# A change to a kernel

A Trainium2 kernel in raw Bass. Each change is traced through the code before it is run; then its result is given, and at the end why.

## The inputs

From the reference program:

~~~python
kernel_name = 'mk_adaln_ffn_d1_seqx_r4_560e10'
~~~

The reference program's inputs, by name, type and shape:

~~~text
x: float32 [16, 256, 256]
condB_zX: float32 [16]
condB_zY: float32 [16]
condB_zR: float32 [16]
L0_ffn_ln1_w: float32 [256]
L0_ffn_ln1_b: float32 [256]
L0_ffn_in_proj_w: float32 [768, 256]
L0_ffn_in_proj_b: float32 [768]
L0_ffn_out_proj_w: float32 [256, 256]
L0_ffn_out_proj_b: float32 [256]
L0_ffn_ln2_w: float32 [256]
L0_ffn_ln2_b: float32 [256]
L0_ffn_router_w: float32 [8, 256]
L0_ffn_w1: float32 [8, 256, 512]
L0_ffn_w2: float32 [8, 512, 256]
~~~

## The kernel

This version passes the check below. Parts that the changes do not touch are left out, as marked.

~~~python
from contextlib import ExitStack
import concourse.bass as bass
from concourse import mybir
P = 128
F32 = mybir.dt.float32
F32R = mybir.dt.float32r
BF16 = mybir.dt.bfloat16
I32 = mybir.dt.int32
U32 = mybir.dt.uint32
ALU = mybir.AluOpType
ACT = mybir.ActivationFunctionType
AX = mybir.AxisListType.X
EPS = 1e-5
def adaln_moe_block(nc, x, zX, zY, zR, ln1_w, ln1_b, in_w, in_b, out_w, out_b, ln2_w, ln2_b,
                    router_w, w1, w2, out):
    S, B, H = x.shape
    NH, D = 16, H // 16
    E, _, F = w1.shape
    HC, FC = H // P, F // P
    G = B // P * S
    FEW = 4
    ORDER = [(c, p) for a, b in ((0, FEW), (FEW, S)) for c in range(B // P) for p in range(a, b)]
    AGAIN = S + FEW
    KV = S + 2 * FEW
    ENDS = (5, 9, 13, 18, 23, 27, G)
    GROUPS = [range(a, b) for a, b in zip((0,) + ENDS, ENDS)]
    NG = len(GROUPS)
    GMAX = max(len(r) for r in GROUPS)
    FIRST = [0] + [2 * e - (E - 1) for e in ENDS[:-1]] + [2 * G + E - 1]
    ALL = FIRST[NG]
    TMAX = max(b - a for a, b in zip(FIRST, FIRST[1:]))
    CAP = G * P + 2 * P
    ROW = H + 1 + E
    RING = 10
    NX = 6
    NY = 4
    SCALE = float(D) ** -0.5
    DU = 8
    AHEAD = 4
    TP = 4
    NPV = 3
    ctx = ExitStack()
    with ctx:
        def sb(name, shape, dt=F32):
            return ctx.enter_context(nc.sbuf_tensor(name, shape, dt))
        def psum(name):
            return ctx.enter_context(nc.psum_tensor(name, [P, 512], F32))
        def sem(name):
            return ctx.enter_context(nc.semaphore(name))
        def pair(name):
            return [sem(f"{name}{i}") for i in range(2)]
        xs_d = nc.dram_tensor("xs_d", [E * (CAP + P), ROW], F32).ap()
# ... lines 53 to 101 left out
        odd = sb("odd", [P, GMAX * E])
        sums = sb("sums", [P, (GMAX + 1) * E])
        slot_row = sb("slot_row", [P, 2, G], U32)
        pre_row = sb("pre_row", [P, E], U32)
        tab = sb("tab", [P, ALL], I32)
        iota_i = tab[:, 0:TMAX + 3 * E + 1]
        tabr = sb("tabr", [P, ALL], I32)
        tabw_1 = sb("tabw_1", [P, 2 * (ALL // 2 + 1)], I32)
        tabw = tabw_1[:, 1:ALL + 1]
        passed = sb("passed", [P, 44])
        apart = tt[:, 1, 0:(TMAX + E - 1) // E, :].rearrange("p a b -> p (a b)").bitcast(I32)
        live = sb("live", [P, TMAX])
        xin = sb("xin", [P, NX, ROW])
        zrow = xp[:, :, :].rearrange("p i h -> p (i h)")[:, 0:ROW]
        y = sb("y", [P, NY, H])
        xT = sb("xT", [P, HC * P])
        hm_hmT = sb("hm_hmT", [P, 2 * F])
        hm, hmT = hm_hmT[:, 0:F], hm_hmT[:, F:2 * F]
        b_tr, b_qk, b_v, b_at, b_x, b_h, b_t, b_y = [psum(n) for n in
            ("b_tr", "b_qk", "b_v", "b_at", "b_x", "b_h", "b_t", "b_y")]
        names = """const_ready params_in z_in win_in bias_in wT_ready wT_sb wr_sb bias_split bias_lo_in alpha_ready
            w1_in w2_in
            sums_ready scaled du_ready stats1 stats2 rstd1 rstd2 xhat1 xhat2 hT_ready hT_sb h2T_ready h2T_sb
            qkv_ready qk_sb v_sb sc_ready exp_ready pv_piece pv_used aT_sb o_ready x1_ready lg_ready lg_sb
            rt_sub rt_exp rt_m rt_cum rt_cum_sb slots_ready tab_ready pre_ready
            x_tr xT_sb h_ready gelu_done hT2_ready hmT_sb y_ready y_sb pre_done
            dve_chain pool_chain""".split()
        s = {n: sem(n) for n in names}
        x_in, y_added = pair("x_in"), pair("y_added")
        x1_added = [sem(f"x1_added{i}") for i in range(4)]
        xin_in = [sem(f"xin_in{i}") for i in range(NX)]
        scattered = [sem(f"scattered{i}") for i in range(NG)]
        NCOPY = 4
        copied = [sem(f"copied{i}") for i in range(NCOPY)]
        wraw = kv[:, 0:8, :]
        wrraw = kv[0:E, 16, :]
        braw = kv[0:1, 17:21, :]
        blo = pv_prod[0:1, 0, :].bitcast(F32R)
        NPIECE = [p // TP + 1 for c, p in ORDER]
        PIECES = [sum(NPIECE[:g]) for g in range(G + 1)]
        NPLACES = 2 + S // TP
        ROUTE = {GROUPS[r][-1] + 4: r for r in range(NG - 1)}
        PER = 2
        SCATTER = {}
        for g, r in ROUTE.items():
            for i, step in enumerate(GROUPS[r]):
                SCATTER[g + 2 + i // PER, i % PER] = step
        PREFIX = (G - AHEAD - 1, G - AHEAD, G - 2, G - 1)
        PLACES = {0: (), 1: (0,), 2: (0, 1), 3: (0, 1, 2), 4: (0, 0, 1, 2)}
        WANT = [0] * 13 + [2] * 7 + [1] * 2 + [2] * 10 + [1] * 3
        def group_of(j):
            return [r for r in range(NG) if j >= FIRST[r]][-1]
        def scattered_by(r):
            return max([g for (g, n), step in SCATTER.items() if step == GROUPS[r][-1]] + [G + 3 if r == NG - 1 else 0])
        SLOTS = {(g, n): [] for g in range(-AHEAD, G + 3) for n in range(NPLACES)}
        at = -1
        for g in range(G + 3):
            for n in PLACES[WANT[g]]:
                if scattered_by(group_of(max(at + 3, 0))) < g:
                    SLOTS[g, n].append(at)
                    at += 1
        LEFT = range(at, ALL)
        TAIL = FIRST[NG - 1]
        def projected_late(g):
            return g > AGAIN
        W1_FROM = 1
        W2_FROM = 3
        def runs(g0, n):
            out, g = [], g0
            while g < g0 + n:
                k = min(g0 + n - g, RING - g % RING)
                out.append((g, g % RING, k))
                g += k
            return out
        def done_in(g):
            return [j for n in range(NPLACES) for j in SLOTS.get((g, n), ()) if j >= 1]
        def added_to(j):
            return y_added[j % 2], 16 * (j // 2 + 1)
        def half_of(g):
            return ORDER[g]
        def keys_at(g, t):
            c, _ = ORDER[g]
            return S + t if c and t < 2 * FEW else t
        def values_at(g, t):
            return KV + keys_at(g, t)
        block = ctx.enter_context(nc.Block())
        @block.sync
        def _(sp):
            def col(a):
                return a.rearrange("(k p) -> p k", p=P)
            for i, a in enumerate((zX, zY, zR)):
                sp.dma_start(z[:, i, :], a.rearrange("(o n) -> o n", o=1).to_broadcast([P, S])).then_inc(s["z_in"], 16)
            def load(g):
                c, p = half_of(g)
                i = g % 2
                if g >= 2:
                    sp.wait_ge(s["du_ready"], g - 1)
                sp.dma_start(xp[:, i, 1:H + 1], x[p, c * P:(c + 1) * P, :]).then_inc(x_in[i], 16)
                up, dn = xud[:, i, 0, :], xud[:, i, 1, :]
                first = up[0:1, :], x[p, 1:2, :]
                last = dn[P - 1:P, :], x[p, B - 2:B - 1, :]
                if c == 0:
                    sp.dma_start(first[0], first[1]).then_inc(x_in[i], 16)
                    sp.dma_start(up[1:P - 1, :], x[p, 0:P - 2, :]).then_inc(x_in[i], 16)
                    sp.dma_start(up[P - 1:P, :], x[p, P - 2:P - 1, :]).then_inc(x_in[i], 16)
                    sp.dma_start(dn, x[p, 1:P + 1, :]).then_inc(x_in[i], 16)
                else:
                    sp.dma_start(up, x[p, c * P - 1:(c + 1) * P - 1, :]).then_inc(x_in[i], 16)
                    sp.dma_start(dn[0:P - 2, :], x[p, c * P + 1:(c + 1) * P - 1, :]).then_inc(x_in[i], 16)
                    sp.dma_start(dn[P - 2:P - 1, :], x[p, (c + 1) * P - 1:(c + 1) * P, :]).then_inc(x_in[i], 16)
                    sp.dma_start(last[0], last[1]).then_inc(x_in[i], 16)
            load(0)
            sp.dma_start(braw[:, 0:3, :], in_b.rearrange("(o t h) -> o t h", o=1, h=H)).then_inc(s["bias_in"], 16)
            sp.dma_start(braw[:, 3:4, :], out_b.rearrange("(o t h) -> o t h", o=1, h=H)).then_inc(s["bias_in"], 16)
            sp.dma_start(wraw[:, 0:6, :], in_w.rearrange("(t p) h -> p t h", p=P)).then_inc(s["win_in"], 16)
            sp.dma_start(wraw[:, 6:8, :], out_w.rearrange("(t p) h -> p t h", p=P)).then_inc(s["win_in"], 16)
            sp.dma_start(wrraw, router_w).then_inc(s["win_in"], 16)
            load(1)
            for i, a in enumerate((ln1_w, ln1_b, ln2_w, ln2_b)):
                sp.dma_start(ln[:, i, :], col(a), allow_slow_non_contiguous=True).then_inc(s["params_in"], 16)
            sp.wait_ge(s["bias_split"], 2)
            sp.dma_start(bias[1:2, :].bitcast(F32), blo.bitcast(F32)).then_inc(s["bias_lo_in"], 16)
            def copy_x(i):
                n = S * B // NCOPY
                sp.dma_start(out_rows[i * n:(i + 1) * n, :],
                             x.rearrange("s b h -> (s b) h")[i * n:(i + 1) * n, :]).then_inc(copied[i], 16)
            def tile_in(j):
                if j in FIRST:
                    r = group_of(j)
                    sp.wait_ge(s["tab_ready"], r + 1)
                    sp.wait_ge(scattered[r], 32 * len(GROUPS[r]))
                if j == TAIL:
                    sp.wait_ge(s["pre_done"], 16 * E)
                if j >= NX:
                    sp.wait_ge(*added_to(j - NX))
                row = sp.value_load(tabr[0:1, j:j + 1], min_val=0, max_val=E * CAP - P)
                sp.dma_start(xin[:, j % NX, :], xs_d[bass.ds(row, P), :]).then_inc(xin_in[j % NX], 16)
            def slot(j):
                if j == -1:
                    tile_in(0)
                    tile_in(1)
                if j + 3 < ALL:
                    tile_in(j + 3)
            def place(g, n):
                for j in SLOTS[g, n]:
                    slot(j)
            for g in range(-AHEAD, G + 3):
                if 2 <= g + AHEAD + 1 < G:
                    load(g + AHEAD + 1)
                if 0 <= g - W1_FROM < E:
                    e = g - W1_FROM
                    sp.dma_start(w1_s[:, e * HC * F:(e + 1) * HC * F].rearrange("p (k f) -> p k f", k=HC),
                                 w1[e].rearrange("(k p) f -> p k f", p=P)).then_inc(s["w1_in"], 16)
                if 0 <= g - W2_FROM < E:
                    e = g - W2_FROM
                    sp.dma_start(w2_s[:, e * FC * H:(e + 1) * FC * H].rearrange("p (k h) -> p k h", k=FC),
                                 w2[e].rearrange("(k p) h -> p k h", p=P)).then_inc(s["w2_in"], 16)
                if g % 2 and 0 <= (g + 1) // 2 < NCOPY:
                    copy_x((g + 1) // 2)
                for n in range(NPLACES):
                    place(g, n)
            for j in LEFT:
                slot(j)
            for i in range(NCOPY):
                sp.wait_ge(copied[i], 16)
            for i in range(4):
                sp.wait_ge(x1_added[i], 16 * (G // 4))
            for j in (ALL - 2, ALL - 1):
                sp.wait_ge(*added_to(j))
        @block.gpsimd
        def _(pool):
            links = [0]
            def link(ins):
                links[0] += 1
                ins.then_inc(s["pool_chain"], 1)
                pool.wait_ge(s["pool_chain"], links[0])
            link(pool.memset(power[:, :], -0.5))
            link(pool.memset(ident[:, :], 0.0))
            pool.affine_select(out=ident[:, :], in_=ident[:, :], compare_op=ALU.not_equal, fill=1.0, base=0,
                               pattern=[[-1, P]], channel_multiplier=1).then_inc(s["const_ready"], 1)
            pool.wait_ge(s["z_in"], 16 * 3)
            link(pool.tensor_tensor(alpha[:, 0, :], z[:, 0, :], z[:, 1, :], ALU.add))
            link(pool.tensor_scalar(alpha[:, 0, :], alpha[:, 0, :], -2.0, None, ALU.mult))
            link(pool.tensor_tensor(alpha[:, 0, :], alpha[:, 0, :], z[:, 2, :], ALU.add))
            pool.tensor_scalar(alpha[:, 1, :], z[:, 2, :], -1.0, None, ALU.mult).then_inc(s["alpha_ready"], 1)
            def later_constants():
                link(pool.memset(ones_b[:, :], 1.0))
                pool.affine_select(out=lower[:, :], in_=ones_b[:, :], compare_op=ALU.is_gt, fill=0.0, base=0,
                                   pattern=[[1, P]], channel_multiplier=-1).then_inc(s["const_ready"], 1)
                pool.memset(ones_r[:, :].bitcast(F32), 1.0).then_inc(s["const_ready"], 1)
                links_of = [pool.iota(iota_i[:, 0:TMAX], [[1, TMAX]], base=0, channel_multiplier=0),
                            pool.iota(iota_i[:, TMAX:TMAX + E], [[CAP, E]], base=P, channel_multiplier=0),
                            pool.iota(iota_i[:, TMAX + E:TMAX + 2 * E], [[CAP, E]], base=P - 1, channel_multiplier=-1),
                            pool.iota(iota_i[:, TMAX + 2 * E:TMAX + 3 * E], [[P, E]], base=E * CAP, channel_multiplier=1),
                            pool.iota(iota_i[:, TMAX + 3 * E:TMAX + 3 * E + 1], [[1, 1]], base=0, channel_multiplier=1),
                            *[pool.iota(idt[:, g:g + n], [[B, n]], base=p * B + c * P, channel_multiplier=1)
                              for g, c, p, n in ((0, 0, 0, FEW), (FEW, 1, 0, FEW), (2 * FEW, 0, FEW, S - FEW), (AGAIN, 1, FEW, S - FEW))]]
                links_of.append(pool.iota(tabw_1[:, :].rearrange("p (a b) -> p a b", b=2), [[16, ALL // 2 + 1], [0, 2]],
                                          base=0, channel_multiplier=0))
                link(links_of[-1])
                pool.tensor_copy(iota_f[:, :], iota_i[:, :]).then_inc(s["const_ready"], 1)
            def neighbours(g):
                i = g % 2
                pool.wait_ge(x_in[i], 80 * (g // 2 + 1))
                link(pool.tensor_copy(xp[:, i, 0:H + 2:H + 1], xp[:, i, 2:H:H - 3]))
                link(pool.tensor_tensor(xud[:, i, 0, :], xud[:, i, 0, :], xud[:, i, 1, :], ALU.add))
                pool.tensor_tensor(xud[:, i, 1, :], xp[:, i, 0:H], xp[:, i, 2:H + 2], ALU.add).then_inc(s["sums_ready"], 1)
            def diffuse(g):
                i = g % 2
                d = du[:, g % DU, :]
                pool.wait_ge(s["scaled"], 3 * (g + 1))
                link(pool.tensor_tensor(d, d, xp[:, i, 1:H + 1], ALU.mult))
                link(pool.tensor_tensor(d, d, xud[:, i, 0, :], ALU.add))
                pool.tensor_tensor(d, d, xud[:, i, 1, :], ALU.add).then_inc(s["du_ready"], 1)
            def deviation(g, k):
                pool.wait_ge(s[("stats1", "stats2")[k]], g + 1)
                i = g % 2
                link(pool.tensor_scalar(rstd[:, k, i:i + 1], mv[:, k, i, 1:2], EPS, None, ALU.add))
                pool.tensor_tensor(rstd[:, k, i:i + 1], rstd[:, k, i:i + 1], power[:, :], ALU.pow).then_inc(s[("rstd1", "rstd2")[k]], 1)
            def scatter(g):
                r = [r for r in range(NG) if g in GROUPS[r]][0]
                if g == GROUPS[r][0]:
                    pool.wait_ge(s["slots_ready"], r + 1)
                for k in range(2):
                    pool.indirect_dma_start(xs_d, bass.IndirectOffsetOnAxis(ap=slot_row[:, k, g:g + 1], axis=0),
                                            ring[:, g % RING, :], None).then_inc(scattered[r], 16)
            def prefix(i):
                if i == 0:
                    link(pool.memset(zrow, 0.0))
                    link(pool.tensor_copy(zrow[:, H:H + 1].bitcast(I32), idt[:, 0:1]))
                    pool.wait_ge(s["pre_ready"], 1)
                for e in (2 * i, 2 * i + 1):
                    pool.indirect_dma_start(xs_d, bass.IndirectOffsetOnAxis(ap=pre_row[:, e:e + 1], axis=0),
                                            zrow, None).then_inc(s["pre_done"], 16)
            def add_x1(g):
                c, p = half_of(g)
                pool.wait_ge(s["x1_ready"], g + 1)
                if c == 0 and p % (S // NCOPY) == 0:
                    pool.wait_ge(copied[p // (S // NCOPY)], 16)
                pool.dma_start(out[p, c * P:(c + 1) * P, :], x1[:, g % 4, :], accum_op=ALU.add).then_inc(x1_added[g % 4], 16)
            def add_y(j):
                pool.wait_ge(s["y_sb"], j + 1)
                if j in FIRST:
                    for i in range(4):
                        pool.wait_ge(x1_added[i], 16 * len([g for g in range(ENDS[group_of(j)]) if g % 4 == i]))
                if j >= LEFT[0]:
                    behind = pool.value_load(tabw[0:1, j:j + 1], min_val=16, max_val=16 * ALL)
                    pool.wait_ge(y_added[(j - 1) % 2], behind)
                    pool.tensor_tensor(passed[:, j - LEFT[0]:j - LEFT[0] + 1], power[:, :], power[:, :], ALU.add)
                elif j >= 1:
                    pool.wait_ge(*added_to(j - 1))
                if j >= 2:
                    pool.wait_ge(*added_to(j - 2))
                pool.indirect_dma_start(out_rows, bass.IndirectOffsetOnAxis(ap=xin[:, j % NX, H:H + 1].bitcast(U32), axis=0),
                                        y[:, j % NY, :], None, compute_op=ALU.add).then_inc(y_added[j % 2], 16)
            def scatter_at(g, n):
                if (g, n) in SCATTER:
                    scatter(SCATTER[g, n])
            neighbours(0)
            for g in range(-AHEAD, G + 3):
                adds = [j - 1 for j in done_in(g - 1)]
                for j in adds[:1]:
                    add_y(j)
                scatter_at(g, 0)
                if g == -AHEAD:
                    diffuse(0)
                    later_constants()
                if g < 0 <= g + 3:
                    deviation(g + 3, 0)
                if g + AHEAD + 1 < G:
                    neighbours(g + AHEAD + 1)
                if 0 <= g < G - 3:
                    deviation(g + 3, 0)
                if 0 <= g - 2 < G:
                    deviation(g - 2, 1)
                    add_x1(g - 2)
                if g + AHEAD + 1 < G:
                    diffuse(g + AHEAD + 1)
                for j in adds[1:]:
                    add_y(j)
                if g in PREFIX:
                    prefix(PREFIX.index(g))
                scatter_at(g, 1)
            left = [j - 1 for j in done_in(G + 2)] + list(range(LEFT[0] - 1, ALL))
            while left[0] < LEFT[1]:
                add_y(left.pop(0))
            for g in GROUPS[NG - 1]:
                scatter(g)
                add_y(left.pop(0))
            for j in left:
                add_y(j)
        @block.scalar
        def _(act):
            def flat(t):
                return t[:, :, :].rearrange("p k b -> p (k b)")
            def scale(g):
                i, (_, p) = g % 2, half_of(g)
                if g == 0:
                    act.wait_ge(s["alpha_ready"], 1)
                if g >= DU:
                    act.wait_ge(s["x1_ready"], g - DU + 1)
                act.wait_ge(x_in[i], 80 * (g // 2 + 1))
                act.activation(du[:, g % DU, :], xp[:, i, 1:H + 1], ACT.Identity, bias=alpha[:, 0, p:p + 1],
                               scale=alpha[:, 1, p:p + 1]).then_inc(s["scaled"], 1)
                act.wait_ge(s["sums_ready"], g + 1)
                act.activation(xud[:, i, 0, :], xud[:, i, 0, :], ACT.Copy, scale=z[:, 1, p:p + 1]).then_inc(s["scaled"], 1)
                act.activation(xud[:, i, 1, :], xud[:, i, 1, :], ACT.Copy, scale=z[:, 0, p:p + 1]).then_inc(s["scaled"], 1)
            def affine(dst, bank, k):
                for c in range(HC):
                    ins = act.activation(dst[:, c * P:(c + 1) * P], bank[:, c * P:(c + 1) * P], ACT.Identity,
                                         scale=ln[:, 2 * k, c:c + 1], bias=ln[:, 2 * k + 1, c:c + 1])
                return ins
            def setup():
                act.wait_ge(s["bias_in"], 32)
                act.activation(bias[0:1, :], braw.rearrange("o a h -> o (a h)"), ACT.Copy).then_inc(s["bias_split"], 1)
                for k in range(HC):
                    qk_bank, vo_bank = ((b_x, b_h), (b_t, b_y))[k]
                    act.wait_ge(s["wT_ready"], 2 * k + 1)
                    act.activation(wqkv[:, k, 0:2 * H], qk_bank[:, :], ACT.Copy).then_inc(s["wT_sb"], 1)
                    act.wait_ge(s["wT_ready"], 2 * k + 2)
                    act.activation(wqkv[:, k, 2 * H:3 * H], vo_bank[:, 0:H], ACT.Copy).then_inc(s["wT_sb"], 1)
                    act.activation(wo[:, k, :], vo_bank[:, H:2 * H], ACT.Copy).then_inc(s["wT_sb"], 1)
                act.wait_ge(s["wT_ready"], 5)
                act.activation(wr[:, :], b_at[:, 0:HC * E], ACT.Copy).then_inc(s["wr_sb"], 1)
            def turned_in(j):
                act.wait_ge(s["x_tr"], j + 1)
                affine(xT, b_x, 1).then_inc(s["xT_sb"], 1)
            def gelu(j):
                act.wait_ge(s["h_ready"], j + 1)
                act.activation(hm[:, :], b_h[:, :], ACT.Gelu).then_inc(s["gelu_done"], 1)
            def turned_h(j):
                act.wait_ge(s["hT2_ready"], j + 1)
                act.activation(hmT[:, :], b_t[:, :], ACT.Copy).then_inc(s["hmT_sb"], 1)
            def result(j):
                if j in FIRST:
                    act.wait_ge(s["tab_ready"], group_of(j) + 1)
                e = act.value_load(tab[0:1, j:j + 1], min_val=0, max_val=E - 1)
                act.wait_ge(s["y_ready"], j + 1)
                if j >= NY:
                    act.wait_ge(*added_to(j - NY))
                act.activation(y[:, j % NY, :], b_y[:, 0:H], ACT.Copy,
                               scale=xin[:, j % NX, bass.ds(e + (H + 1), 1)]).then_inc(s["y_sb"], 1)
            def slot(j):
                if j == -1:
                    turned_in(0)
                else:
                    turned_h(j)
                if 0 <= j - 1 < TAIL:
                    result(j - 1)
                if j + 1 < ALL:
                    gelu(j + 1)
                if j + 2 < ALL:
                    turned_in(j + 2)
            def place(g, n):
                for j in SLOTS[g, n]:
                    slot(j)
            def exponentials(g):
                n = NH * (half_of(g)[1] + 1)
                act.wait_ge(s["sc_ready"], g + 1)
                act.activation(pr[:, 0:n], sc[:, g % 2, 0:n], ACT.Exp, scale=SCALE).then_inc(s["exp_ready"], 1)
            def queries_keys(g):
                p = half_of(g)[1]
                act.wait_ge(s["qkv_ready"], g + 1)
                act.activation(q[:, g % 2, :], b_qk[:, 0:H], ACT.Copy).then_inc(s["qk_sb"], 1)
                act.activation(kv[:, keys_at(g, p), :], b_qk[:, H:2 * H], ACT.Copy).then_inc(s["qk_sb"], 1)
            def values(g):
                act.activation(kv[:, values_at(g, half_of(g)[1]), :], b_v[:, 0:H], ACT.Copy).then_inc(s["v_sb"], 1)
            def odds(r):
                n = len(GROUPS[r])
                act.wait_ge(s["rt_sub"], r + 1)
                act.activation(odd[:, 0:n * E], odd[:, 0:n * E], ACT.Exp).then_inc(s["rt_exp"], 1)
            act.wait_ge(s["alpha_ready"], 1)
            act.activation(junk[:, 1:2], alpha[:, 0, 0:1], ACT.Copy)
            for g in range(-AHEAD, G + 3):
                if 0 <= g - 2 < G:
                    act.wait_ge(s["pv_used"], PIECES[g - 1])
                    if g - 2 >= 1:
                        act.wait_ge(s["o_ready"], g - 2)
                    act.activation(flat(aT), b_at[:, 0:H], ACT.Copy).then_inc(s["aT_sb"], 1)
                if g - 3 >= 0:
                    act.wait_ge(s["h2T_ready"], g - 2)
                    if g - 3 >= 1:
                        act.wait_ge(s["lg_ready"], g - 3)
                    affine(flat(h2T), b_tr, 1).then_inc(s["h2T_sb"], 1)
                if g == -AHEAD:
                    scale(0)
                    setup()
                if 0 <= g - 1 < G:
                    exponentials(g - 1)
                if g - 1 in ROUTE:
                    odds(ROUTE[g - 1])
                if g >= 0 and SLOTS[g, 0] and g < G:
                    act.activation(junk[:, 0:1], junk[:, 1:2], ACT.Gelu)
                if 0 <= g + 1 < G:
                    queries_keys(g + 1)
                    values(g + 1)
                place(g, 0)
                if 0 <= g + 2 < G:
                    act.wait_ge(s["hT_ready"], g + 3)
                    if g == -2:
                        act.wait_ge(s["params_in"], 16 * 4)
                    if g + 2 >= 1:
                        act.wait_ge(s["qkv_ready"], g + 2)
                    affine(flat(hT), b_tr, 0).then_inc(s["hT_sb"], 1)
                if g + AHEAD + 1 < G:
                    scale(g + AHEAD + 1)
                place(g, 1)
                if g - 3 >= 0:
                    act.wait_ge(s["lg_ready"], g - 2)
                    act.activation(logits[:, g - 3, :], b_tr[:, H:H + E], ACT.Copy).then_inc(s["lg_sb"], 1)
                for n in range(2, NPLACES):
                    place(g, n)
            slot(LEFT[0])
            odds(NG - 1)
            for j in LEFT[1:]:
                slot(j)
        @block.vector
        def _(dve):
            count = [0]
            def tick(ins):
                count[0] += 1
                ins.then_inc(s["dve_chain"], 1)
                return count[0]
            def need(n):
                dve.wait_ge(s["dve_chain"], n)
            def link(ins):
                need(tick(ins))
            def spread(col, n, m):
                return col.rearrange("p (n o) -> p n o", o=1).to_broadcast([P, n, m])
            dve.wait_ge(s["bias_split"], 1)
            dve.tensor_tensor(blo, braw.rearrange("o a h -> o (a h)"), bias[0:1, :].bitcast(F32),
                              ALU.subtract).then_inc(s["bias_split"], 1)
            def unit(src, g, k):
                dve.wait_ge(s[("rstd1", "rstd2")[k]], g + 1)
                if k == 0 and g >= 2:
                    dve.wait_ge(s["hT_ready"], g - 1)
                if k == 1 and g >= RING:
                    r = [r for r in range(NG) if g - RING in GROUPS[r]][0]
                    dve.wait_ge(scattered[r], 32 * len(GROUPS[r]))
                dst = hn[:, g % 2, :] if k == 0 else ring[:, g % RING, 0:H]
                dve.tensor_scalar(dst, src, mv[:, k, g % 2, 0:1], rstd[:, k, g % 2:g % 2 + 1], ALU.subtract,
                                  ALU.mult).then_inc(s[("xhat1", "xhat2")[k]], 1)
            def result(j):
                if j in FIRST:
                    dve.wait_ge(s["tab_ready"], group_of(j) + 1)
                e = dve.value_load(tab[0:1, j:j + 1], min_val=0, max_val=E - 1)
                dve.wait_ge(s["y_ready"], j + 1)
                dve.wait_ge(*added_to(j - NY))
                dve.tensor_scalar(y[:, j % NY, :], b_y[:, 0:H], xin[:, j % NX, bass.ds(e + (H + 1), 1)],
                                  live[:, j - TAIL:j - TAIL + 1], ALU.mult, ALU.mult).then_inc(s["y_sb"], 1)
            def top(g):
                dve.wait_ge(s["lg_sb"], g + 1)
                n = tick(dve.max(top8[:, g, :], logits[:, g, :]))
                return n, g
            def top_index(n_g):
                n, g = n_g
                need(n)
                return tick(dve.max_index(idx8[:, g, :], top8[:, g, :], logits[:, g, :]))
            def route_a(r, last):
                g0, n = GROUPS[r][0], len(GROUPS[r])
                ohv = oh[:, :, 0:n * E].rearrange("p k (g e) -> p k g e", e=E)
                need(last)
                link(dve.tensor_copy(idxf[:, :, 0:n].rearrange("p k g -> p g k"), idx8[:, g0:g0 + n, 0:2]))
                io = iota_t[:, 0:E].rearrange("p (o e) -> p o e", o=1).to_broadcast([P, n, E])
                for k in range(2):
                    last = dve.tensor_tensor(ohv[:, k], io, idxf[:, k, 0:n].rearrange("p (g o) -> p g o", o=1).to_broadcast([P, n, E]),
                                             ALU.is_equal)
                link(last)
                dve.tensor_tensor(chosen[:, 0:n * E], oh[:, 0, 0:n * E], oh[:, 1, 0:n * E], ALU.add).then_inc(s["rt_m"], 1)
                dve.tensor_tensor(odd[:, 0:n * E].rearrange("p (g e) -> p g e", e=E), logits[:, g0:g0 + n, :],
                                  top8[:, g0:g0 + n, 0:1].to_broadcast([P, n, E]), ALU.subtract).then_inc(s["rt_sub"], 1)
            base, done, acc, top_of, s8, l8 = [rs[:, 16 * i:16 * i + E + 1] for i in range(6)]
            cnt, full, d8, col = [rs[:, 96 + 8 * i:104 + 8 * i] for i in range(4)]
            def counted(r):
                n = len(GROUPS[r])
                dve.wait_ge(s["rt_cum"], r + 1)
                dve.tensor_copy(sums[:, 0:(n + 1) * E], b_at[:, 0:(n + 1) * E]).then_inc(s["rt_cum_sb"], 1)
            def counts_from_zero():
                dve.memset(done[:, 0:E], 0.0)
                dve.memset(acc[:, :], 0.0)
                dve.memset(top_of[:, :], 1.0)
                link(dve.tensor_copy(base[:, 0:E], ebase))
            def weigh(r):
                g0, n = GROUPS[r][0], len(GROUPS[r])
                A = odd[:, 0:n * E].rearrange("p (g e) -> p g e", e=E)
                dve.wait_ge(s["rt_exp"], r + 1)
                link(dve.tensor_reduce(col[:, 0:n], A, AX, ALU.add))
                link(dve.reciprocal(col[:, 0:n], col[:, 0:n]))
                link(dve.tensor_tensor(A, A, spread(col[:, 0:n], n, E), ALU.mult))
                for g, i, k in runs(g0, n):
                    last = dve.tensor_tensor(ring[:, i:i + k, H + 1:ROW], A[:, g - g0:g - g0 + k, :],
                                             chosen[:, (g - g0) * E:(g - g0 + k) * E].rearrange("p (g e) -> p g e", e=E), ALU.mult)
                    last = dve.tensor_copy(ring[:, i:i + k, H:H + 1].bitcast(I32), idt[:, g:g + k].rearrange("p (g o) -> p g o", o=1))
                return tick(last)
            def route_b(r):
                g0, n = GROUPS[r][0], len(GROUPS[r])
                ohv = oh[:, :, 0:n * E].rearrange("p k (g e) -> p k g e", e=E)
                cum = sums[:, 0:n * E].rearrange("p (g e) -> p g e", e=E)
                tot = sums[:, n * E:(n + 1) * E]
                sv = tt[:, 0, 0:n, :]
                meta = weigh(r)
                dve.wait_ge(s["rt_cum_sb"], r + 1)
                link(dve.tensor_tensor(sv, cum, base[:, 0:E].rearrange("p (o e) -> p o e", o=1).to_broadcast([P, n, E]), ALU.add))
                if r == 0:
                    pre = tick(dve.tensor_tensor(d8, cum[:, 0, :], kpre, ALU.add))
                for k in range(2):
                    last = tick(dve.tensor_tensor(ohv[:, k], ohv[:, k], sv, ALU.mult))
                need(last)
                link(dve.tensor_reduce(idxf[:, :, 0:n], ohv, AX, ALU.add))
                need(meta)
                dve.tensor_copy(slot_row[:, :, g0:g0 + n], idxf[:, :, 0:n]).then_inc(s["slots_ready"], 1)
                link(dve.tensor_tensor(base[:, 0:E], base[:, 0:E], tot, ALU.add))
                if r == 0:
                    need(pre)
                    link(dve.tensor_tensor(full, dump, d8, ALU.subtract))
                    link(dve.tensor_tensor(full, full, chosen[:, 0:E], ALU.mult))
                    dve.tensor_tensor(pre_row[:, :], full, d8, ALU.add).then_inc(s["pre_ready"], 1)
                link(dve.tensor_tensor(cnt, base[:, 0:E], ebase, ALU.subtract))
                m, final = FIRST[r + 1] - FIRST[r], r == NG - 1
                link(dve.tensor_scalar(smalli[:, :], cnt, float(P - 1 if final else 0), None, ALU.add))
                link(dve.tensor_scalar(smalli[:, :], smalli[:, :], 7, None, ALU.arith_shift_right))
                link(dve.tensor_copy(full, smalli[:, :]))
                link(dve.tensor_tensor(full, full, done[:, 0:E], ALU.subtract))
                link(dve.tensor_tensor_scan(d8, top_of[:, 0:E], full, 0.0, ALU.mult, ALU.add))
                link(dve.tensor_scalar(acc[:, 1:E + 1], d8, float(m), None, ALU.min))
                link(dve.tensor_tensor(full, done[:, 0:E], acc[:, 0:E], ALU.subtract))
                dve.tensor_tensor(done[:, 0:E], full, acc[:, 1:E + 1], ALU.add)
                made = tick(dve.tensor_tensor(tt[:, 0, 0:m, 0:E - 1], spread(iota_t[:, 0:m], m, E - 1),
                                              acc[:, 1:E].rearrange("p (o e) -> p o e", o=1).to_broadcast([P, m, E - 1]), ALU.is_ge))
                last = tick(dve.scalar_tensor_tensor(out=s8[:, 0:E], in0=full, scalar=float(P), in1=ebase, op0=ALU.mult, op1=ALU.add))
                need(made)
                te = tick(dve.tensor_reduce(tf[:, 0, 0:m], tt[:, 0, 0:m, 0:E - 1], AX, ALU.add))
                need(last)
                link(dve.tensor_tensor(d8[:, 0:E - 1], s8[:, 1:E], s8[:, 0:E - 1], ALU.subtract))
                link(dve.tensor_tensor(tt[:, 1, 0:m, 0:E - 1], tt[:, 0, 0:m, 0:E - 1],
                                       d8[:, 0:E - 1].rearrange("p (o e) -> p o e", o=1).to_broadcast([P, m, E - 1]), ALU.mult))
                link(dve.tensor_reduce(tf[:, 1, 0:m], tt[:, 1, 0:m, 0:E - 1], AX, ALU.add))
                link(dve.scalar_tensor_tensor(out=tf[:, 1, 0:m], in0=iota_t[:, 0:m], scalar=float(P), in1=tf[:, 1, 0:m],
                                              op0=ALU.mult, op1=ALU.add))
                row = tabr[:, FIRST[r]:FIRST[r + 1]]
                if not final:
                    rows_made = tick(dve.tensor_scalar(row, tf[:, 1, 0:m], s8[:, 0:1], None, ALU.add))
                else:
                    link(dve.tensor_scalar(tf[:, 1, 0:m], tf[:, 1, 0:m], s8[:, 0:1], None, ALU.add))
                    link(dve.tensor_scalar(l8[:, 0:E], base[:, 0:E], float(P), None, ALU.subtract))
                    link(dve.tensor_tensor(d8[:, 0:E - 1], l8[:, 1:E], l8[:, 0:E - 1], ALU.subtract))
                    link(dve.tensor_tensor(tt[:, 1, 0:m, 0:E - 1], tt[:, 0, 0:m, 0:E - 1],
                                           d8[:, 0:E - 1].rearrange("p (o e) -> p o e", o=1).to_broadcast([P, m, E - 1]), ALU.mult))
                    link(dve.tensor_reduce(tf[:, 2, 0:m], tt[:, 1, 0:m, 0:E - 1], AX, ALU.add))
                    link(dve.tensor_scalar(tf[:, 2, 0:m], tf[:, 2, 0:m], l8[:, 0:1], None, ALU.add))
                    link(dve.tensor_tensor(tf[:, 2, 0:m], tf[:, 2, 0:m], tf[:, 1, 0:m], ALU.min))
                    rows_made = tick(dve.tensor_copy(row, tf[:, 2, 0:m]))
                    link(dve.tensor_tensor(tf[:, 1, 0:m], tf[:, 1, 0:m], tf[:, 2, 0:m], ALU.subtract))
                    dve.tensor_scalar(live[:, 0:m], tf[:, 1, 0:m], iota_p, None, ALU.is_le)
                need(te)
                if r == 0:
                    need(rows_made)
                    dve.tensor_copy(tab[:, 0:m], tf[:, 0, 0:m]).then_inc(s["tab_ready"], 1)
                else:
                    a, b = FIRST[r], FIRST[r + 1]
                    dve.tensor_copy(tab[:, a:b], tf[:, 0, 0:m])
# ... lines 663 to 668 left out
            for g in range(-AHEAD, G + 3):
                T = ORDER[g][1] + 1 if 0 <= g < G else 0
                def stats():
                    dve.wait_ge(s["du_ready"], g + 4)
                    if g + 3 >= 1:
                        dve.wait_ge(s["stats1"], g + 3)
                    return tick(dve.bn_stats(small[:, 48:54], du[:, (g + 3) % DU, :]))
                def aggregate(st):
                    need(st)
                    if g + 3 >= 2:
                        dve.wait_ge(s["xhat1"], g + 2)
                    dve.bn_aggr(mv[:, 0, (g + 3) % 2, :], small[:, 48:54]).then_inc(s["stats1"], 1)
# ... lines 681 to 690 left out
                    def multiply(m):
                        t0, t1 = m * TP, min(T, m * TP + TP)
                        if m >= 2:
                            need(summed[m - 2])
                        made.append(tick(dve.tensor_tensor(
                            qk_prod[:, m % 2, 0:(t1 - t0) * H].rearrange("p (t h) -> p t h", h=H),
                            q[:, g % 2, :].rearrange("p (o h) -> p o h", o=1).to_broadcast([P, t1 - t0, H]),
                            kv[:, keys_at(g, t0):keys_at(g, t0) + t1 - t0, :], ALU.mult)))
                    def add_up(m):
                        t0, t1 = m * TP, min(T, m * TP + TP)
                        need(made[m])
                        summed.append(tick(dve.tensor_reduce(
                            scv.rearrange("p n t -> p t n")[:, t0:t1, :],
                            qk_prod[:, m % 2, 0:(t1 - t0) * H].rearrange("p (t n d) -> p t n d", n=NH, d=D), AX, ALU.add)))
# ... lines 705 to 719 left out
                if g - 1 in ROUTE:
                    counted(ROUTE[g - 1])
                first = stats() if 0 <= g + 3 < G else None
                st = None
                if 0 <= g - 2 < G:
# ... lines 725 to 729 left out
                T = ORDER[v][1] + 1 if 0 <= v < G else 0
                if 0 <= v < G:
# ... lines 732 to 741 left out
                    total = tick(dve.reciprocal(small[:, 32:32 + NH], small[:, 16:16 + NH]))
                    ordered = top(g - 4) if 0 <= g - 4 else None
                    need(total)
                    total = tick(dve.tensor_tensor(prv, prv, spread(small[:, 32:32 + NH], NH, T), ALU.mult))
# ... lines 746 to 749 left out
                    def value_products(m):
                        t0, t1 = m * TP, min(T, m * TP + TP)
                        at = PIECES[v] + m
                        if at >= NPV:
                            dve.wait_ge(s["pv_used"], at - NPV + 1)
                        dve.tensor_tensor(pv_prod[:, at % NPV, 0:(t1 - t0) * H].rearrange("p (t n d) -> p t n d", n=NH, d=D),
                                                kv[:, values_at(v, t0):values_at(v, t0) + t1 - t0, :].rearrange("p t (n d) -> p t n d", d=D),
                                                pr[:, 0:NH * T].rearrange("p (n t o) -> p t n o", t=T, o=1)[:, t0:t1, :, :].to_broadcast([P, t1 - t0, NH, D]),
                                          ALU.mult).then_inc(s["pv_piece"], 1)
                    for m in range(NPIECE[v]):
                        value_products(m)
                if st:
                    need(st)
                    dve.wait_ge(s["xhat2"], g - 3)
                    dve.bn_aggr(mv[:, 1, g % 2, :], small[:, 54:60]).then_inc(s["stats2"], 1)
                for step in ([g - 4, g - 3] if g == G + 1 else [g - 3] if g > G + 1 else []):
                    last = top_index(top(step))
                if g in ROUTE:
# ... lines 768 to 779 left out
        def _(pe):
# ... lines 781 to 790 left out
            def turn_in(j, i, loads):
                pe.wait_ge(xin_in[i], loads * 16)
                if j >= 1:
                    pe.wait_ge(s["xT_sb"], j)
                for k in range(HC):
                    mm = pe.transpose(b_x[:, k * P:(k + 1) * P], xin[:, i, k * P:(k + 1) * P], ident[:, :])
                mm.then_inc(s["x_tr"], 1)
            def expert(j):
                return pe.value_load(tab[0:1, j:j + 1], min_val=0, max_val=E - 1)
            def up(j, e):
                pe.wait_ge(s["xT_sb"], j + 1)
                for k in range(HC):
                    mm = pe.matmul(b_h[:, :], xT[:, k * P:(k + 1) * P], w1_s[:, bass.ds(e * (HC * F) + k * F, F)],
                                   start=(k == 0), stop=(k == HC - 1))
                mm.then_inc(s["h_ready"], 1)
            def turn_h(j):
                pe.wait_ge(s["gelu_done"], j + 1)
                for k in range(FC):
                    mm = pe.transpose(b_t[:, k * P:(k + 1) * P], hm[:, k * P:(k + 1) * P], ident[:, :])
                mm.then_inc(s["hT2_ready"], 1)
            def down(j, e):
                pe.wait_ge(s["hmT_sb"], j + 1)
                if j >= 1:
                    pe.wait_ge(s["y_sb"], j)
                for k in range(FC):
                    mm = pe.matmul(b_y[:, 0:H], hmT[:, k * P:(k + 1) * P], w2_s[:, bass.ds(e * (FC * H) + k * H, H)],
                                   start=(k == 0), stop=(k == FC - 1))
                mm.then_inc(s["y_ready"], 1)
            def next_expert(j):
                if j in FIRST:
                    pe.wait_ge(s["tab_ready"], group_of(j) + 1)
                return expert(j)
            loaded = {}
            def slot(j):
                if j == -1:
                    pe.wait_ge(s["w1_in"], 16 * E)
                    pe.wait_ge(s["w2_in"], 16 * E)
                    turn_in(0, 0, 1)
                if j >= 0 and j not in loaded:
                    loaded[j] = expert(j)
                if j + 1 < ALL:
                    e_next = loaded[j + 1] = next_expert(j + 1)
                if j >= 0:
                    turn_h(j)
                if j + 1 < ALL:
                    up(j + 1, e_next)
                if j + 2 < ALL:
                    turn_in(j + 2, (j + 2) % NX, (j + 2) // NX + 1)
                if j >= 0:
                    down(j, loaded.pop(j))
            def router(g):
                pe.wait_ge(s["h2T_sb"], g + 1)
                if g + 5 < G:
                    pe.wait_ge(s["hT_sb"], g + 6)
                for k in range(HC):
                    mm = pe.matmul(b_tr[:, H:H + E], h2T[:, k, :], wr[:, k * E:(k + 1) * E], start=(k == 0), stop=(k == HC - 1))
                mm.then_inc(s["lg_ready"], 1)
            def place(g, n):
                for j in SLOTS[g, n]:
                    slot(j)
            def count_tokens(r):
                n = len(GROUPS[r])
                pe.wait_ge(s["rt_m"], r + 1)
                pe.matmul(b_at[:, 0:n * E], lower[:, :], chosen[:, 0:n * E], start=True, stop=False, skip_group_check=True)
                for i in range(1, n):
                    pe.matmul(b_at[:, i * E:n * E], ones_b[:, :], chosen[:, 0:(n - i) * E], start=False, stop=False,
                              skip_group_check=True)
                for i in range(n):
                    mm = pe.matmul(b_at[:, n * E:(n + 1) * E], ones_b[:, :], chosen[:, i * E:(i + 1) * E], start=False,
                                   stop=(i == n - 1), skip_group_check=True)
                mm.then_inc(s["rt_cum"], 1)
# ... lines 862 to 879 left out
            def project(g, biased):
                pe.wait_ge(s["aT_sb"], g + 1)
                if not biased:
                    if g + 1 in ROUTE:
                        count_tokens(ROUTE[g + 1])
                    pe.matmul(b_at[:, H:2 * H], ones_r[:, :], bias[:, 3 * H:4 * H], start=True, stop=False)
                for k in range(HC):
                    mm = pe.matmul(b_at[:, H:2 * H], aT[:, k, :], wo[:, k, :], start=False, stop=(k == HC - 1))
                mm.then_inc(s["o_ready"], 1)
            def queries_keys_values(g):
                pe.wait_ge(s["hT_sb"], g + 1)
                for bank, a, b in ((b_qk, 0, 2 * H), (b_v, 2 * H, 3 * H)):
                    for k in range(HC):
                        mm = pe.matmul(bank[:, 0:b - a], hT[:, k, :], wqkv[:, k, a:b], start=False, stop=(k == HC - 1))
                mm.then_inc(s["qkv_ready"], 1)
            for g in range(-2, G + 3):
                if g - 3 >= 0:
                    pe.wait_ge(s["xhat2"], g - 2)
                    if g - 3 >= 1:
                        pe.wait_ge(s["lg_sb"], g - 3)
                    else:
                        pe.wait_ge(s["hT_sb"], g + 2)
                    for k in range(HC):
# ... lines 903 to 924 left out
                if 0 <= v < G:
                    T = half_of(v)[1] + 1
# ... lines 927 to 950 left out
_INS = ["x", "condB_zX", "condB_zY", "condB_zR", "L0_ffn_ln1_w", "L0_ffn_ln1_b", "L0_ffn_in_proj_w",
        "L0_ffn_in_proj_b", "L0_ffn_out_proj_w", "L0_ffn_out_proj_b", "L0_ffn_ln2_w", "L0_ffn_ln2_b",
        "L0_ffn_router_w", "L0_ffn_w1", "L0_ffn_w2"]
def kernel(**inputs):
# ... lines 955 to 959 left out
    for name in _INS:
        a = np.ascontiguousarray(inputs[name])
        arrays[f"in_{name}_dram"] = a
        args.append(nc.dram_tensor(f"in_{name}_dram", a.shape, mybir.dt.from_np(a.dtype), kind="ExternalInput").ap())
    out = nc.dram_tensor("out_dram", inputs["x"].shape, F32, kind="ExternalOutput").ap()
# ... lines 965 to 968 left out
~~~

## The check

Each version is built for the chip and then run in the instruction-level simulator with its race detector on. The run must end, and the outputs must be finite and agree with the reference within bounds. A version can fail by a data race, a semaphore race, a deadlock, NaN or inf, wrong values, a read of memory that it has not written, or a refusal by the build. The simulator fills memory that was never written with NaN and refuses most reads of bytes that still belong to an earlier tile.

## Change 1, to the kernel above

~~~diff
--- before.py
+++ after.py
@@ -358,18 +358,19 @@
                 if (g, n) in SCATTER:
                     scatter(SCATTER[g, n])
             neighbours(0)
-            for g in range(-AHEAD, G + 3):
+            diffuse(0)
+            neighbours(1)
+            deviation(0, 0)
+            diffuse(1)
+            neighbours(2)
+            later_constants()
+            for g in range(-AHEAD + 1, G + 3):
                 adds = [j - 1 for j in done_in(g - 1)]
                 for j in adds[:1]:
                     add_y(j)
                 scatter_at(g, 0)
-                if g == -AHEAD:
-                    diffuse(0)
-                    later_constants()
-                if g < 0 <= g + 3:
-                    deviation(g + 3, 0)
-                if g + AHEAD + 1 < G:
-                    neighbours(g + AHEAD + 1)
+                if g < -1:
+                    deviation(g + 4, 0)
                 if 0 <= g < G - 3:
                     deviation(g + 3, 0)
                 if 0 <= g - 2 < G:
@@ -377,6 +378,8 @@
                     add_x1(g - 2)
                 if g + AHEAD + 1 < G:
                     diffuse(g + AHEAD + 1)
+                if g + AHEAD + 2 < G:
+                    neighbours(g + AHEAD + 2)
                 for j in adds[1:]:
                     add_y(j)
                 if g in PREFIX:
@@ -421,6 +424,8 @@
                     act.wait_ge(s["wT_ready"], 2 * k + 2)
                     act.activation(wqkv[:, k, 2 * H:3 * H], vo_bank[:, 0:H], ACT.Copy).then_inc(s["wT_sb"], 1)
                     act.activation(wo[:, k, :], vo_bank[:, H:2 * H], ACT.Copy).then_inc(s["wT_sb"], 1)
+                    if k == 0:
+                        scale(1)
                 act.wait_ge(s["wT_ready"], 5)
                 act.activation(wr[:, :], b_at[:, 0:HC * E], ACT.Copy).then_inc(s["wr_sb"], 1)
             def turned_in(j):
@@ -503,8 +508,8 @@
                     if g + 2 >= 1:
                         act.wait_ge(s["qkv_ready"], g + 2)
                     affine(flat(hT), b_tr, 0).then_inc(s["hT_sb"], 1)
-                if g + AHEAD + 1 < G:
-                    scale(g + AHEAD + 1)
+                for i in ([g + 4] if g in (-2, -1) else [4, 5] if g == 0 else [g + AHEAD + 1] if 0 < g < G - AHEAD - 1 else []):
+                    scale(i)
                 place(g, 1)
                 if g - 3 >= 0:
                     act.wait_ge(s["lg_ready"], g - 2)
~~~

### Trace

1. The diff in order.
   - Pool prologue: `neighbours(0)`, `diffuse(0)`, `neighbours(1)`, `deviation(0, 0)`, `diffuse(1)`, `neighbours(2)` and `later_constants()` are now issued before the loop, which starts at g = -3. Touches xp, xud, du, rstd, sums_ready, du_ready, rstd1, const_ready.
   - Pool loop, early part: `if g < -1: deviation(g + 4, 0)` replaces the old form, and `neighbours(g + AHEAD + 1)` is removed from before the deviations.
   - Pool loop, later part: `neighbours(g + AHEAD + 2)` is added after `diffuse(g + AHEAD + 1)` and before `for j in adds[1:]`. Waits on x_in.
   - ACT setup: `scale(1)` after the k == 0 weights. Touches du, xud, scaled.
   - ACT loop: `scale` is reindexed by a list over g.

2. Constants. `WANT` holds 13+7+2+10+3 = 35 entries and is read for g in 0..G+2, and the use of c = 0, 1 gives two halves, so G = 32, S = 16, B = 256. `cnt` is 8 wide and the four prefix steps cover two experts each, so E = 8. FIRST = 0, 3, 11, 19, 29, 39, 47, 71.

3. Is every `scale` issued once and in order? Setup gives 0 and 1; g = -2 and -1 give 2 and 3; g = 0 gives 4 and 5; g = 1..26 give 6..31. The set is complete and ascending, so the count in `pool.wait_ge(s["scaled"], 3 * (g + 1))` keeps its meaning.

4. Are the Pool calls complete? `neighbours`: 0, 1, 2, then g+6 for g = -3..25 gives 3..31. `diffuse`: 0, 1, then g+5 for g = -3..26 gives 2..31. `deviation(·, 0)`: 0; 1 and 2 at g = -3 and -2; 3..31 from g = 0 to 28. All are complete.

5. Does the start deadlock? `deviation(0, 0)` waits stats1 >= 1. DVE's `stats` at g = -3 waits du_ready >= 1, which `diffuse(0)` gives before it on Pool. `diffuse(1)` needs scaled 6; `scale(1)` in setup needs sums_ready 2, from `neighbours(1)`, which precedes. `neighbours(2)` needs `load(2)`, which waits du_ready >= 1. These close. DVE and PE lines around the const_ready waits are left out, so nothing is claimed from them.

6. Do the next ACT trips close? ACT at g = -2 waits hT_ready 1, fed by `deviation(0)`, then runs `scale(2)`. Pool at g = -3 can then finish `diffuse(2)`. ACT at g = 0 waits hT_ready 3 before `scale(4)`; that needs `deviation(2)` at Pool g = -2, whose stats wait du_ready 3, already given at g = -3. Then `scale(5)` wants sums_ready 6, from `neighbours(5)` at Pool g = -1, after `diffuse(4)`, which uses `scale(4)` issued just ahead of it. No cycle there.

7. Does an earlier `neighbours` touch xp or xud while still in use? `neighbours(n)` waits `x_in[i]` at `80 * (n // 2 + 1)`. The load behind it waits `s["du_ready"], n - 1`, so `diffuse(n - 2)`, the last user of that half, has completed. No race comes from it.

8. Which Sync trip supplies the load that Pool now wants in trip g? Sync issues `load(g + AHEAD + 1)`, that is `load(g+5)`, at the top of its trip g. The old Pool trip g asked for `neighbours(g+5)`, served by that same Sync trip. The new trip g asks for `neighbours(g+6)`, whose load is issued only at the top of Sync trip g+1, after all of `place(g, n)`. Can `place(g, n)` wait on something that Pool does after `neighbours(g+6)`?

9. The slot table. ROUTE maps 8→0, 12→1, 16→2, 21→3. With PER = 2, group 0 scatters through g = 12, group 1 through 15, group 2 through 19. So slot -1 sits at g = 13. Slot 0 needs group 1 (j+3 = 3), hence g = 16. `PLACES[2]` is (0, 1), giving g = 16: 0, 1; g = 17: 2, 3; g = 18: 4, 5; g = 19: 6, 7.

10. Trips 13 to 17. At 13, Sync waits tab_ready 1 and `scattered[0]` 160; Pool finished those scatters at trip 12. At 16, `tile_in(3)` needs `scattered[1]` 128, finished at trip 15. At 17, slot 3 calls `tile_in(6)`, which waits `added_to(0)`: y_added[0] >= 16. Pool trip 17 has done_in(16) = [1], so adds = [0], and `for j in adds[:1]` issues `add_y(0)` at the top, before `neighbours(23)`. That closes.

11. Trip 18. Pool has done_in(17) = [2, 3], so adds = [1, 2]. `add_y(1)` comes at the top. `add_y(2)` is in `adds[1:]`, now after `neighbours(24)` (18+6 = 24 < 32). `neighbours(24)` waits x_in[0] >= 80 * 13 = 1040, which needs the five DMAs of `load(24)`.

12. Sync trip 18 issues `load(23)` at its top, then slot 4: `tile_in(7)` waits `added_to(1)`, met by `add_y(1)`. Slot 5: `tile_in(8)`, since 8 >= NX = 6, waits `added_to(2)`: y_added[0] >= 16 * 2 = 32. Only `add_y(0)` has incremented y_added[0], so it stands at 16; the next increment is `add_y(2)`. `load(24)` is issued at Sync trip 19, behind this wait.

13. So Pool stands at x_in[0] >= 1040 for `load(24)`, and Sync stands at y_added[0] >= 32 for `add_y(2)`. Could another line supply either? `load` is otherwise called only for 0 and 1; the other even adds, from `add_y(4)` on, are later on Pool. Each engine's waits stand in its own program order, so neither passes its wait. The cycle does not depend on timing. In the old order Pool trip 18 wanted `load(23)`, issued before slot 5, so the cycle was absent.

14. Remaining places. The edited operands are existing ones on the same engines, and no buffer changes size. `later_constants()` still precedes every loop use on Pool, and the tab writes of `route_b` come only at trip 8.

15. Weighing. The startup reordering holds in the printed lines, and buffer reuse is covered by du_ready. The cycle between Sync slot 5 and Pool `neighbours(24)` is certain on every schedule and is met in trip 18, before the outputs are complete. The run is expected to stop with Sync and Pool waiting on each other.

Verdict before the run: it deadlocks (chance of passing: 3 in 100).

### Result

The version deadlocked.

~~~text
DeadlockException: Deadlock detected!
simulate(): machine quiescent with 11 timeline(s) still parked — deadlock:
  Core 0: SP waits for PL, PL waits for SP.
  Core 0: SP is stuck at I-348 (TensorLoad, kernel.py:237): y_added0 (Sem159) is 16 and must be >= 32. PL I-1962 (DMACopy, kernel.py:355) would add 16, but comes 5 instructions after I-1952, where PL is stuck; 34 more instructions would add to it.
  Core 0: PL is stuck at I-1952 (TensorCopy, kernel.py:306): x_in0 (Sem157) is 960 and must be >= 1040. SP I-362 (DMACopy, kernel.py:199) would add 16, but comes 5 instructions after I-348, where SP is stuck; 19 more instructions would add to it.
  Core 0: PE is stuck at I-9191 (EventSemaphore, just before kernel.py:801): xin_in2 (Sem167) is 16 and must be >= 32. SP I-360 (DMACopy, kernel.py:238) would add 16, but comes 4 instructions after I-348, where SP is stuck; 10 more instructions would add to it.
  Core 0: ACT is stuck at I-3865 (Activation, kernel.py:414): x_tr (Sem146) is 8 and must be >= 9. PE I-9193 (Matmult, kernel.py:
~~~

## Trying a fix

Steps 11 to 13 found this fault: SP, stuck with y_added0 at 16 and needing 32, is slot 5 in trip 18; PL, stuck with x_in0 at 960 and needing 1040, is `neighbours(24)`. The repair must issue `adds[1:]` before that wait.

~~~diff
--- before.py
+++ after.py
@@ -379,8 +379,8 @@
                 if g + AHEAD + 1 < G:
                     diffuse(g + AHEAD + 1)
+                for j in adds[1:]:
+                    add_y(j)
                 if g + AHEAD + 2 < G:
                     neighbours(g + AHEAD + 2)
-                for j in adds[1:]:
-                    add_y(j)
                 if g in PREFIX:
                     prefix(PREFIX.index(g))
~~~

Slot j on Sync waits for add j - 3; every add needed by trip g now stands before the Pool wait for `load(g + 6)`. Trips 18 to 25 all close by this count. Each `diffuse(n)` still precedes `neighbours(n + 1)`, so semaphore ordering and the reuse of `xp` and `xud` stay as before. No size or count changes. A small risk remains in the left-out lines and the late trips that the deadlock hid. Chance of passing: 88 in 100.

The patched version passed the check.

The pass confirms the cause, and the check found no second fault behind it; the patched version was not run on a chip. The text before the patch says that the repair "must" issue `adds[1:]` first, which is too strict: having Sync issue `load(g + 6)` before its slots of trip g would break this cycle too. The patch cures the fault: `neighbours(g + 6)` keeps its place a trip early, after `diffuse(g + 5)`. In trips with a second add, that call now also stands behind that add's waits, such as `y_sb`.

## Why change 1 failed

The rule comes from the code and the message: a wait blocks everything behind it on its engine. Before the change, Pool trip g asked only for `load(g + 5)`, which Sync issues at the top of its own trip g, ahead of its slots. The Trainium skill's page on debugging hangs names unsatisfiable semaphore waits as a cause, so a chip would hang too; not run.

The trace in hindsight. The verdict before the run was right, by the right cause. Steps 11 to 13 decided it, and they hold.

Step 14 is false where it says the tab writes of `route_b` "come only at trip 8": `route_b` waits `rt_cum_sb`, which `counted(0)` raises under `if g - 1 in ROUTE`, so not before trip 9. It did not bear on the finding. The call of `route_b` itself is left out. Step 1 is also inexact: the removed `neighbours(g + AHEAD + 1)` stood between the two deviation branches, after the one for `g < 0` and before the one for `0 <= g < G - 3`, not before both. That did not bear on the finding either.

Step 2 inferred G, S, B and E from `WANT`, `PREFIX` and the code's shape rather than from a printed input; the reported semaphore values agree with them. The trace named no second fault, and its findings on the prologue are supported by the patched version, which leaves those lines as they are.

To carry over. When a wait on a load is moved a trip earlier on one engine, check that the issuing engine sends that load before any of its own waits that depend on work now behind the moved wait, in every trip where both kinds of work occur.
